# A change to a kernel

A Trainium2 kernel in raw Bass. Each change is traced through the code before it is run; then its result is given, and at the end why.

## The inputs

From the reference program:

~~~python
kernel_name = 'mk_sandwich_d1_jaxref_r8_52352d'
_drawn_inputs = setup_inputs
def setup_inputs(seed: int=0):
    np.random.seed(seed)
    _w = jnp.asarray
    def _L0_attn_setup():
        import jax, jax.numpy as jnp
        import numpy as np
        import math
        B, T, E = (2, 256, 256)
        G, QPG, D = (4, 4, 128)
        def sinusoidal_pe(t, d, dtype):
            pos = jnp.arange(t, dtype=jnp.float32)[:, None]
            i = jnp.arange(0, d, 2, dtype=jnp.float32)
            inv_freq = jnp.exp(-(jnp.log(10000.0) * i / d))
            ang = pos * inv_freq
            pe = jnp.zeros((t, d), dtype=jnp.float32)
            pe = pe.at[:, 0::2].set(jnp.sin(ang)).at[:, 1::2].set(jnp.cos(ang))
            return pe.astype(dtype)
        key = jax.random.key(seed)
        ks = jax.random.split(key, 6)
        s = lambda fan_in: 1.0 / math.sqrt(fan_in)
        return {'x': jax.random.normal(ks[0], (B, T, E), dtype=jnp.float32), 'wq': jax.random.uniform(ks[1], (E, G * QPG * D), jnp.float32, -s(E), s(E)), 'bq': jax.random.uniform(ks[2], (G * QPG * D,), jnp.float32, -s(E), s(E)), 'wkv': jax.random.uniform(ks[3], (E, 2 * G * D), jnp.float32, -s(E), s(E)), 'bkv': jax.random.uniform(ks[4], (2 * G * D,), jnp.float32, -s(E), s(E)), 'wo': jax.random.uniform(ks[5], (G * QPG * D, E), jnp.float32, -s(G * QPG * D), s(G * QPG * D))}
    _L0_attn_in = _L0_attn_setup()
    def _L0_ffn_setup():
        import jax, jax.numpy as jnp
        import numpy as np
        H = 256
        F = 176
        E = 64
        TOP_K = 6
        CAP = 64
        SCALE = 1.0
        F_SH = 2 * F
        B, S = (1, 256)
        key = jax.random.key(seed)
        ks = jax.random.split(key, 8)
        s = 0.02
        return {'hidden_states': jax.random.normal(ks[0], (B, S, H), jnp.float32), 'gate_w': jax.random.normal(ks[1], (E, H), jnp.float32) * s, 'w_gate': jax.random.normal(ks[2], (E, H, F), jnp.float32) * s, 'w_up': jax.random.normal(ks[3], (E, H, F), jnp.float32) * s, 'w_down': jax.random.normal(ks[4], (E, F, H), jnp.float32) * s, 'sh_gate': jax.random.normal(ks[5], (F_SH, H), jnp.float32) * s, 'sh_up': jax.random.normal(ks[6], (F_SH, H), jnp.float32) * s, 'sh_down': jax.random.normal(ks[7], (H, F_SH), jnp.float32) * s}
    _L0_ffn_in = _L0_ffn_setup()
    _d = {'L0_attn_x': _L0_attn_in['x'], 'L0_attn_wq': _L0_attn_in['wq'], 'L0_attn_bq': _L0_attn_in['bq'], 'L0_attn_wkv': _L0_attn_in['wkv'], 'L0_attn_bkv': _L0_attn_in['bkv'], 'L0_attn_wo': _L0_attn_in['wo'], 'L0_ffn_gate_w': _L0_ffn_in['gate_w'], 'L0_ffn_w_gate': _L0_ffn_in['w_gate'], 'L0_ffn_w_up': _L0_ffn_in['w_up'], 'L0_ffn_w_down': _L0_ffn_in['w_down'], 'L0_ffn_sh_gate': _L0_ffn_in['sh_gate'], 'L0_ffn_sh_up': _L0_ffn_in['sh_up'], 'L0_ffn_sh_down': _L0_ffn_in['sh_down']}
    _x0 = _d['L0_attn_x']
    _d['L0_attn_x'] = jax.random.normal(jax.random.fold_in(jax.random.key(seed), 1), (8, 512, 256), dtype=_x0.dtype)
    del _x0
    return _d
def setup_inputs(seed=0):
    import zlib
    import numpy as np
    out = dict(_drawn_inputs(seed))
    spreads = {}
    factors = {'L0_attn_bq': 2.822,
     'L0_ffn_gate_w': 3.506,
     'L0_ffn_w_gate': 2.861,
     'L0_ffn_w_up': 2.748,
     'L0_ffn_w_down': 2.758}
    for name, (base, spread) in spreads.items():
        noise = np.random.default_rng([zlib.crc32(name.encode()), seed]).standard_normal(out[name].shape)
        drawn = base * np.exp(spread * noise) if base else spread * noise
        out[name] = jnp.asarray(drawn.astype(out[name].dtype))
    for name, factor in factors.items():
        out[name] = (out[name] * factor).astype(out[name].dtype)
    return out
~~~

## The kernel

This version passes the check below. Parts that the changes do not touch are left out, as marked.

~~~python
from contextlib import ExitStack
import concourse.bass as bass
from concourse import mybir
F32 = mybir.dt.float32
F32R = mybir.dt.float32r
BF16 = mybir.dt.bfloat16
I32 = mybir.dt.int32
U32 = mybir.dt.uint32
ALU = mybir.AluOpType
ACT = mybir.ActivationFunctionType
AX = mybir.AxisListType.X
P = 128
TOP_K = 6
CAP = 64
# ... lines 15 to 17 left out
class Chan:
    def __init__(self, bank, full, taken):
        self.bank, self.full, self.taken = bank, full, taken
def build(nc, x, wq, bqT, wkv, bkvT, wo, gwT, w_in, w_out, sgT, suT, sdT, consts, out):
    NB, T, E = x.shape
    NQ = wq.shape[1] // P
    NG = wkv.shape[1] // (2 * P)
# ... lines 25 to 27 left out
    NE, F = 2 * w_in.shape[0], w_in.shape[4] // 2
    FS = sgT.shape[1]
    NT = NB * T
    FCH = [(f, min(P, FS - f)) for f in range(0, FS, P)]
    NF = len(FCH)
    HT = T // 2
# ... lines 34 to 37 left out
    SUMROWS = NT + TRASH
    S4 = float(P) ** -0.25
    N = NB * NQ
    NP = NE // 2
    LAST = NB - 1
    assert T == 512 and E == 256 and F % 2 == 0 and NE == 64 and NQ == 16 and NG == 4 and NF == 3
    table = nc.dram_tensor("token_table", [NT + 1, ROW], F32, kind="Internal").ap()
    x2_dram = nc.dram_tensor("x2_rows", [NT, E], F32, kind="Internal").ap()
# ... lines 46 to 49 left out
    table_rows = table[0:NT, :].rearrange("(b i p) e -> b p i e", p=P, i=TT)
    ffn_rows = sums[0:NT, :].rearrange("(b i p) e -> b p i e", p=P, i=TT)
    x2_runs = x2_dram.rearrange("(b p i) e -> b p i e", p=P, i=TT)
    sum_runs = [sums[a * SUMROWS:a * SUMROWS + NT, :].rearrange("(b p i) e -> b p i e", p=P, i=TT)
                for a in range(2)]
    out_runs = out.rearrange("b (p i) e -> b p i e", p=P)
    with ExitStack() as ctx:
        def sem(name):
            return ctx.enter_context(nc.semaphore(name))
# ... lines 59 to 61 left out
        def place(name, shape, dt):
            size = 4 if dt in (F32, F32R, I32, U32) else 2
            for n in shape[1:]:
                size *= n
            t = nc.alloc_sbuf_tensor_at(name, shape, dt, offset=at[0])
            at[0] += (size + 31) // 32 * 32
            return t
        weights_at = at[0]
        wq_h, wq_l = (place(f"wq_{s}", [P, EC, NQ * P], F32R) for s in "hl")
        wkv_h, wkv_l = (place(f"wkv_{s}", [P, EC, 2 * NG * P], F32R) for s in "hl")
        wkv_end = at[0]
        wo_h, wo_l = (place(f"wo_{s}", [P, NQ, E], F32R) for s in "hl")
        weights_end = at[0]
        sg_h, sg_l = (place(f"sg_{s}", [P, EC, FS], F32R) for s in "hl")
        su_h, su_l = (place(f"su_{s}", [P, EC, FS], F32R) for s in "hl")
        sd_h, sd_l = (place(f"sd_{s}", [P, NF, E], F32R) for s in "hl")
        gw = place("gw", [P, EC, 2, NE], F32R)
        ident = place("ident", [P, P], F32)
# ... lines 80 to 85 stand in the diff
        work_at = at[0]
        xn_h, xn_l = (place(f"xn_{s}", [P, EC, T], F32R) for s in "hl")
        k_both = place("k_both", [P, 2, 2, T], F32R)
        k_h, k_l = (k_both[:, s] for s in range(2))
        v_h, v_l = (place(f"v_{s}", [P, TT, NG * P], F32R) for s in "hl")
        heads_at = at[0]
        q_sum = place("q_sum", [P, T], F32)
        q_h, q_l = (place(f"q_{s}", [P, 2, T], F32R) for s in "hl")
        tri = [P * (i * (i + 1) // 2) for i in range(TT + 1)]
        prob = place("prob", [P, 2, tri[TT]], F32)
        PLACES = (3, 3, 2, 2)
        inv2 = [P * sum(PLACES[k] * (TT - k) for k in range(j)) for j in range(TT + 1)]
# ... lines 98 to 122 left out
        keys = place("keys", [P, CAP + T], F32)
# ... lines 124 to 128 left out
        zero_f = keys[:, CAP:CAP + ROW]
# ... lines 130 to 155 left out
        firsts = [place("firsts0", [P, NP // 2, CAP], F32)]
        assert at[0] <= weights_end
        at[0] = heads_end
        firsts.append(place("firsts1", [P, NP // 2, CAP], F32))
        assert at[0] <= stage_at
        at[0] = stage_at
        NX, ND = 8, 4
        dsum = [place(f"dsum{i}", [P, E], F32) for i in range(ND)]
        at[0] = stage_at
        gate_s, up_s = ([place(f"{n}{k}", [P, HT], F32) for k in range(2)] for n in ("gate_s", "up_s"))
        GATHERS_CLEAR = 4
        at[0] = tail_at + NX * ROW * 4 - 4 * HT * 4
        assert at[0] >= tail_at + GATHERS_CLEAR * ROW * 4
        sig_p, act_p = ([place(f"{n}{k}", [P, HT], F32) for k in range(2)] for n in ("sig_p", "act_p"))
        at[0] = tail_at
        xg = [place(f"xg{i}", [P, ROW], F32) for i in range(NX)]
        xt = [place(f"xt{i}", [P, EC, P], F32) for i in range(2)]
        logit_b = nc.alloc_sbuf_tensor_at("logit_b", [P, 2, NE + 2], F32, offset=at[0] - 2 * EC * P * 4)
# ... lines 174 to 182 stand in the diff
        idx_g = place("idx_g", [P, NP], I32)
        idx_s = place("idx_s", [P, NP], I32)
        after_experts = at[0]
        x2b_h, x2b_l = (place(f"x2b_{s}", [P, EC, HT], F32R) for s in "hl")
        ab_h, ab_l = (place(f"ab_{s}", [P, NF, HT], F32R) for s in "hl")
        sig_b = place("sig_b", [P, HT], F32)
        gated_b = place("act_b", [P, HT], F32)
        sig_t = place("sig_t", [P, HT], F32)
        gated_t = place("act_t", [P, HT], F32)
        mirror = place("mirror", [P, CAP], F32)
        list_t = place("list_t", [P, NE], F32)
        assert at[0] <= heads_end, (at[0], heads_end)
# ... lines 195 to 207 left out
        bank = {n: ctx.enter_context(nc.psum_tensor(f"bank_{n}", [P, 512], F32))
# ... lines 209 to 211 left out
        dma_const, dma_zero, dma_x = sem("dma_const"), sem("dma_zero"), sem("dma_x")
        dma_ident, dma_bias, dma_pe = sem("dma_ident"), sem("dma_bias"), sem("dma_pe")
        dma_wq = sem("dma_wq")
        dma_stage = [sem(f"dma_stage{i}") for i in range(3)]
        dma_x2, dma_rows, dma_x2in = sem("dma_x2"), sem("dma_rows"), sem("dma_x2in")
        dma_ffn = [sem(f"dma_ffn{k}") for k in range(2)]
        dma_firsts, dma_firsts_in = sem("dma_firsts"), sem("dma_firsts_in")
        dma_w = [sem(f"dma_w{s}") for s in range(NW)]
        dma_g = [sem(f"dma_g{i}") for i in range(NX)]
        dma_s, dma_out = [sem(f"dma_s{i}") for i in range(2)], sem("dma_out")
        dma_f = [sem(f"dma_f{b}") for b in range(NB)]
        zero_made = sem("zero_made")
        consts_made = sem("consts_made")
        split_high, split_low, rest_low = sem("split_high"), sem("split_low"), sem("rest_low")
        rest_made = sem("rest_made")
        exp_made, row_inv, prob_made = (sem(n) for n in ("exp_made", "row_inv", "prob_made"))
        pt_high, values_in = (sem(n) for n in ("pt_high", "values_in"))
        o_high, o_low, out_in, y0_out, y1_out = (
            sem(n) for n in ("o_high", "o_low", "out_in", "y0_out", "y1_out"))
        pos_high, pos_low = sem("pos_high"), sem("pos_low")
        xn_high, v_high, x2_high = sem("xn_high"), sem("v_high"), sem("x2_high")
        var_made, inv_made = sem("var_made"), sem("inv_made")
        x_normed, y_normed, x2_made, x2_normed = (
            sem(n) for n in ("x_normed", "y_normed", "x2_made", "x2_normed"))
        top_made, mask_made, router_exp, weights_made = (
            sem(n) for n in ("top_made", "mask_made", "router_exp", "weights_made"))
        tanh_raw = sem("tanh_raw")
        lists_made, dma_mirror = sem("lists_made"), sem("dma_mirror")
        tanh_made, gate_made, a_high, a_low = ([sem(f"{n}{k}") for k in range(2)]
                                               for n in ("tanh_made", "gate_made", "a_high", "a_low"))
# ... lines 242 to 247 stand in the diff
        same_made, target_made, second_made, same_in = (
            sem(f"e_{n}") for n in ("same_made", "target_made", "second_made", "same_in"))
        sum_dve, stats_made, bias_made, final_normed, final_made = (
            sem(n) for n in ("sum_dve", "stats_made", "bias_made", "final_normed", "final_made"))
        vec_step, pool_step = sem("vec_step"), sem("pool_step")
        ring = [Chan(bank[n], sem(f"{n}_full"), sem(f"{n}_taken")) for n in RING]
        BESIDE = {
            (0, 1): ("v", 0, 0), (1, 0): ("v", 0, 1), (3, 1): ("k", 1), (4, 2): ("v", 1, 0), (5, 2): ("v", 1, 1),
            (6, 1): ("x2t", 0), (6, 2): ("rt", 0), (7, 1): ("k", 2), (7, 2): ("mt", 0), (8, 0): ("gu", 0, 0),
            (8, 1): ("gu", 0, 1), (8, 2): ("gu", 0, 2), (9, 0): ("sd", 0), (9, 1): ("x2t", 1), (9, 2): ("rt", 1),
            (10, 0): ("mt", 1), (10, 1): ("gu", 1, 0), (10, 2): ("gu", 1, 1), (11, 0): ("k", 3),
            (11, 2): ("gu", 1, 2), (13, 1): ("sd", 1), (14, 0): ("tx", 0), (14, 1): ("tx", 1), (15, 0): ("k", 0)}
# ... lines 260 to 309 left out
        def o_parts(u):
            return [slice(0, T)] if u < N - 1 else [slice(0, HT), slice(HT, T)]
        def out_tiles(u):
            return (o_h[:], o_l[:]) if u < N - 1 else (q_h[:, 0, :], q_l[:, 0, :])
        def out_bank(u):
            return bank["o"] if u < N - 1 else use("out", u)[0]
# ... lines 316 to 347 left out
        LEFT = {step: Chan(bank[n], sem(f"{n}_gate_full"), sem(f"{n}_gate_taken"))
                for step, n in ((("gu", L1, 0, 0), "y0"), (("gu", L1, 0, 1), "y1"), (("gu", LAST, 1, 0), "o"))}
        def use(*step):
            if step in LEFT:
                c = LEFT[step]
                return c.bank, c.full, c.taken, 0
            u, place_ = divmod(USE[step], len(ring))
            c = ring[place_]
            return c.bank, c.full, c.taken, u
# ... lines 357 to 398 left out
        for k in range(2):
            for c in range(EC):
                src = stage[c][:, 0:2 * NG * P].rearrange("p (g two d) -> p g two d", two=2, d=P)
                hi, lo = (t[:, c, :].rearrange("p (g two d) -> p g two d", two=2, d=P) for t in (wkv_h, wkv_l))
                parts.append((c, src[:, :, k, :], hi[:, :, k, :], lo[:, :, k, :], (S4, 1.0)[k]))
        def wq_parts(k, first, end):
            for c in range(EC):
                cols = slice(k * n + first, k * n + end)
# ... lines 407 to 445 left out
        NZ = 16 * (-(-(2 * SUMROWS - NT) // ZERO_PER) + 1)
        def sync_program(sp):
            def load_piece(n):
# ... lines 449 to 452 left out
                for src, a, w, rowsn in sources:
                    dst = stage[i][0:rowsn, a:a + w]
                    if len(src.shape) == 3:
                        dst = dst.rearrange("p (c f) -> p c f", c=src.shape[1])
                    sp.dma_start(dst, src).then_inc(dma_stage[i], 16)
            def load_const(t, c0, n, landed):
                sp.dma_start(t, consts[:, c0:c0 + n]).then_inc(landed, 16)
            c0 = 2 * P + T + HT + 2
            mirror_in = consts[0:CAP, c0:c0 + CAP]
            sp.dma_start(xio[:], x_rows[0]).then_inc(dma_x, 16)
            load_piece(0)
            load_piece(1)
            load_const(ident[:], 0, P, dma_ident)
            sp.dma_start(bq_s[:], bqT).then_inc(dma_bias, 16)
            sp.dma_start(bkv_s[:], bkvT).then_inc(dma_bias, 16)
            quarter = NQ * P // 4
            for first, landed in ((0, dma_wq), (quarter, dma_stage[2])):
                src = wq[:, first:first + quarter].rearrange("(c p) n -> p c n", p=P)
                dst = stage[2][:].rearrange("p (c n) -> p c n", c=EC)[:, :, first:first + quarter]
                sp.dma_start(dst, src).then_inc(landed, 16)
                if not first:
                    load_const(pe_t[:], P, T, dma_pe)
# ... lines 475 to 480 stand in the diff
            zero_left, per, n0 = 2 * SUMROWS - NT, ZERO_PER, NT
            while zero_left:
                m = min(per, zero_left)
                if m >= P:
                    m = m // P * P
                    sp.dma_start(sums[n0:n0 + m, :].rearrange("(p r) e -> p r e", p=P),
                                 zero_f[:, 0:E].rearrange("p (o e) -> p o e", o=1).to_broadcast([P, m // P, E])
                                 ).then_inc(dma_zero, 16)
                else:
                    sp.dma_start(sums[n0:n0 + m, :], zero_f[0:m, 0:E]).then_inc(dma_zero, 16)
                n0 += m
                zero_left -= m
            sp.dma_start(table[NT:NT + 1, :], zero_f[0:1, 0:ROW]).then_inc(dma_zero, 16)
# ... lines 494 to 525 left out
            def load_pair(j):
# ... lines 527 to 530 left out
                for rows_ in (slice(0, SPREAD), slice(SPREAD, F2)):
# ... lines 532 to 542 left out
            sp.dma_start(mirror[0:CAP, :], mirror_in).then_inc(dma_mirror, 16)
# ... lines 544 to 550 left out
            sp.wait_ge(tok_made, 1)
            sp.dma_start(firsts_dram.rearrange("o (j c) -> (o j) c", c=CAP), tok2[0:NE:2, 0:CAP]
# ... lines 553 to 556 left out
            n = NP // 2 * CAP
# ... lines 558 to 562 left out
            for j in range(NW, NP):
                load_pair(j)
            sp.wait_ge(dma_x2, 16 * NB)
            for b in range(NB):
                sp.wait_ge(down_in, NP // NW * NW + 1 + b * 5 // 8)
# ... lines 568 to 570 left out
            def store_out(b, parts=1):
                for k in range(parts):
                    q = slice(TT // parts * k, TT // parts * (k + 1))
# ... lines 574 to 576 left out
            for copy in range(2):
                sp.wait_ge(dma_s[copy], 16 * (NP // 2))
# ... lines 579 to 587 left out
        def tensor_program(pe):
            def mm(o, l, r, start=False, stop=False):
                return pe.matmul(o, l, r, start=start, stop=stop, skip_group_check=True)
            def mm3(o, l, r, start):
                mm(o, l[0], r[0], start=start)
                mm(o, l[0], r[1])
                return mm(o, l[1], r[0], stop=True)
            def turn_x(b, c):
# ... lines 596 to 599 left out
                for i in range(TT):
                    last = pe.transpose(bk[:, i * P:(i + 1) * P], xio[:, i, c * P:(c + 1) * P], ident[:])
# ... lines 602 to 621 left out
            def make_v(b, half, s2):
# ... lines 623 to 626 left out
                views = [w[:, :, :].rearrange("p c (g two d) -> p c g two d", two=2, d=P)[:, :, g0:g0 + ng, 1, :]
# ... lines 628 to 641 left out
            def scores(n, i):
# ... lines 643 to 651 left out
                if i == 0:
                    mm(bk[:, 0:2 * P].rearrange("p (s k) -> p s k", s=2), q_h[:, r, 0:P], k_both[:, :, g % 2, 0:P],
                       start=True)
                    mm(bk[:, 0:P], q_l[:, r, 0:P], k_h[:, g % 2, 0:P], stop=True).then_inc(full, 1)
# ... lines 656 to 658 left out
            def turn(n, j):
# ... lines 660 to 664 left out
                for i in range(j, TT):
                    last = pe.transpose(bk[:, (i - j) * P:(i - j + 1) * P],
                                        prob[:, r, tri[i] + j * P:tri[i] + (j + 1) * P], ident[:])
# ... lines 668 to 692 left out
            def project_out(u):
# ... lines 694 to 698 left out
                for r in range(2):
# ... lines 700 to 702 left out
                    for i in range(2):
                        at_ = slice(r * HT + i * P, r * HT + (i + 1) * P)
                        last = mm3(bank[f"y{half}"][:, i * E:(i + 1) * E], [o_[:, at_] for o_ in out_tiles(u)],
                                   [w[:, h + r, :] for w in (wo_h, wo_l)], start=h == r == i == 0)
                last.then_inc(out_in, 1)
            def turn_x2(b, k):
# ... lines 709 to 711 left out
                for c in range(EC):
                    for i in range(2):
                        last = pe.transpose(bk[:, c * HT + i * P:c * HT + (i + 1) * P],
                                            rows[:, 2 * k + i, c * P:(c + 1) * P], ident[:])
                last.then_inc(full, 1)
            def route(b, k):
# ... lines 718 to 724 left out
                for i in range(2):
                    o_ = bk[:, 2 * i * NE:2 * (i + 1) * NE]
                    for c in range(EC):
                        xh, xl = (a[:, c, i * P:(i + 1) * P] for a in (x2h, x2l))
                        mm(o_, xh, gw[:, c, :, :].rearrange("p s n -> p (s n)"), start=c == 0)
                        last = mm(o_[:, 0:NE], xl, gw[:, c, 0, :], stop=c == EC - 1)
                last.then_inc(full, 1)
            def turn_mask(b, k):
# ... lines 733 to 735 left out
                for i in range(2):
                    last = pe.transpose(bk[0:NE, i * P:(i + 1) * P], mask[:, 2 * k + i, :], ident[:])
                last.then_inc(full, 1)
            def turn_last_masks():
# ... lines 740 to 742 left out
                for i in range(2):
                    last = pe.transpose(bk[:, i * P:(i + 1) * P], mask[:, 2 * i:2 * i + 2, :].rearrange("p l n -> p (l n)"), ident[:])
                last.then_inc(full, 1)
            def turn_lists():
# ... lines 747 to 749 left out
                mm(bk[0:CAP, 0:NE], first[NE:2 * NE, :], ident[NE:2 * NE, NE:2 * NE], start=True, stop=True
# ... lines 751 to 755 left out
                mm(bk[0:NE, 0:CAP], list_t[0:CAP, :], mirror[0:CAP, :], start=True, stop=True).then_inc(full, 1)
# ... lines 757 to 782 left out
            for n in range(WARM):
                mm(bank["o"][:, 0:E], zero_f[:, 0:P], zero_f[:, 0:E], start=True, stop=True)
# ... lines 785 to 787 left out
            for n in range(2):
                mm(bank["o"][:, 0:E], zero_f[:, 0:P], zero_f[:, 0:E], start=True, stop=True)
# ... lines 790 to 868 left out
            pe.wait_ge(var_made, VARS.index(("x2", LAST, 1)) + 1)
            gate_up(L1, 0, 1, (0,))
            route(LAST, 1)
            gate_up(L1, 0, 1, (1,))
            gate_up(LAST, 1, 0)
            turn_last_masks()
            shared_down(L1, 1)
            gate_up(LAST, 1, 1)
            gate_up(LAST, 1, 2)
            shared_down(L1, 0)
            gate_up(LAST, 0, 0)
            turn_lists()
# ... lines 881 to 890 stand in the diff
                bk = bank[f"y{j % 2}"]
                if j > 1:
                    pe.wait_ge(xt_made, j - 1)
                pe.wait_ge(dma_g[j % NX], 16 * (j // NX + 1))
                src = xg[j % NX][:, 0:E].rearrange("p (m c) -> p m c", c=EC)
                for c in range(EC):
                    last = pe.transpose(bk[:, c * P:(c + 1) * P], src[:, :, c], ident[:])
                last.then_inc(x_turned, 1)
            def expert_in(j):
                r, bk = j % 2, bank[f"s{j % 2}"]
                if j > 1:
                    pe.wait_ge(act_made, j - 1)
                pe.wait_ge(xt_made, j + 1)
                pe.wait_ge(dma_w[j % NW], 48 * (j // NW + 1))
                for u in range(2):
                    for c in range(EC):
                        last = mm(bk[u * CAP:(u + 1) * CAP, 0:2 * F], xt[r][:, c, u * CAP:(u + 1) * CAP],
                                  w_gu[j % NW][:, u, c, :], start=c == 0, stop=c == EC - 1)
                last.then_inc(gate_in, 1)
            def activations_turn(j):
                r, bk = j % 2, bank["of"[j % 2]]
# ... lines 912 to 915 left out
                for c in range(2):
                    last = pe.transpose(bk[0:F2, c * P:(c + 1) * P], src[:, :, c], ident[:])
                last.then_inc(act_turned, 1)
            def expert_out(j):
                r, bk = j % 2, bank[f"t{j % 2}"]
# ... lines 921 to 923 left out
                for u in range(2):
                    for c in range(2):
                        last = mm(bk[u * CAP:(u + 1) * CAP, 0:E], atr[r][0:F2, c, u * CAP:(u + 1) * CAP],
                                  w_dn[j % NW][0:F2, u, c, :], start=c == 0, stop=c == 1)
                last.then_inc(down_in, 1)
            def add_second(j):
                pe.wait_ge(same_made, j + 1)
                pe.wait_ge(second_made, j + 1)
                mm(bank[f"t{j % 2}"][0:CAP, 0:E], same[j % 2][CAP:2 * CAP, :], dsum[j % ND][CAP:2 * CAP, :], stop=True
# ... lines 933 to 936 left out
            for j in range(NP):
                if j + 1 < NP:
                    expert_in(j + 1)
                activations_turn(j)
                if j + 2 < NP:
# ... lines 942 to 945 left out
            add_second(NP - 1)
        def scalar_program(act):
# ... lines 948 to 1000 left out
            def y_out(b):
# ... lines 1002 to 1007 left out
                act.activation(rows[:, 0:2, 0:E], bank["y0"][:].rearrange("p (i e) -> p i e", i=2), ACT.Copy
# ... lines 1009 to 1193 left out
            def expert_turn(j):
                act.wait_ge(x_turned, j + 1)
                act.activation(xt[j % 2][:, :, :].rearrange("p c n -> p (c n)"), bank[f"y{j % 2}"][:, 0:EC * P],
                               ACT.Copy).then_inc(xt_made, 1)
            def expert_act(j):
                act.wait_ge(gate_in, j + 1)
                act.activation(ex[j % 2][:], bank[f"s{j % 2}"][:, 0:F], ACT.Tanh, scale=0.5).then_inc(gate_tanh, 1)
            def activations_turn(j):
                act.wait_ge(act_turned, j + 1)
                act.activation(atr[j % 2][0:F2, :, :].rearrange("p c n -> p (c n)"), bank["of"[j % 2]][0:F2, 0:2 * P],
                               ACT.Copy).then_inc(atr_made, 1)
            def expert_out(j):
# ... lines 1206 to 1208 left out
                act.activation(dsum[j % ND][CAP:2 * CAP, :], bank[f"t{j % 2}"][CAP:2 * CAP, 0:E], ACT.Copy
                               ).then_inc(second_made, 1)
            def first_out(j):
                act.wait_ge(same_in, j + 1)
                act.activation(dsum[j % ND][0:CAP, :], bank[f"t{j % 2}"][0:CAP, 0:E], ACT.Copy).then_inc(d_made, 1)
# ... lines 1214 to 1216 left out
            for j in range(NP):
                if j + 1 < NP:
                    expert_act(j + 1)
                activations_turn(j)
                if j + 2 < NP:
# ... lines 1222 to 1225 left out
            first_out(NP - 1)
# ... lines 1227 to 1231 left out
        def vector_program(dve):
            steps = [0]
            def done(instruction):
                steps[0] += 1
                instruction.then_inc(vec_step, 1)
                dve.wait_ge(vec_step, steps[0])
            def split(n):
                _, src, hi, lo, scale = parts[n]
                dve.wait_ge(split_high, n + 1)
                dve.scalar_tensor_tensor(out=lo, in0=src, scalar=scale, in1=plain(hi), op0=ALU.mult, op1=ALU.subtract
                                         ).then_inc(split_low, 1)
            def variance(sources, statt, mvt, nwt):
# ... lines 1244 to 1246 left out
                done(last)
# ... lines 1248 to 1250 left out
            def normed(o, s_, i):
                return dve.tensor_scalar(o, s_, mv[:, i, 0:1], nw[:, 0, i:i + 1], ALU.subtract, ALU.mult)
# ... lines 1253 to 1281 left out
            def position(step, bias):
# ... lines 1283 to 1286 left out
                dve.scalar_tensor_tensor(out=sum_of(step), in0=bk[:], scalar=bias, in1=pe_t[:], op0=ALU.add, op1=ALU.add
# ... lines 1288 to 1300 left out
            def narrow_rest(n):
                bk, full, _, u = use("s", n, 0)
                dve.wait_ge(full, u + 1)
                dve.tensor_tensor(prob[:, n % 2, 0:P], bk[:, P:2 * P], causal[:, T - P:T], ALU.add).then_inc(rest_made, 1)
            def maxima(n, i):
                bk, full, taken, u = use("s", n, i)
                r, w = n % 2, (i + 1) * P
                if i == 0:
                    dve.wait_ge(rest_made, n + 1)
                    dve.tensor_tensor_reduce(out=prob[:, r, 0:P], in0=bk[:, 0:P], in1=prob[:, r, 0:P],
                                             scale=-1.0, scalar=BIG, op0=ALU.add, op1=ALU.min,
# ... lines 1312 to 1314 left out
                dve.tensor_tensor_reduce(out=prob[:, r, tri[i]:tri[i + 1]], in0=bk[:, 0:w], in1=causal[:, T - w:T],
                                         scale=-1.0, scalar=BIG, op0=ALU.add, op1=ALU.min,
# ... lines 1317 to 1326 left out
            def output_low(u):
                g = u // 2 * 2 % NQ // QPG
                high, low = out_tiles(u)
                for cols in o_parts(u):
                    made = use("out", u)[2] if cols.start and u == N - 1 else o_low
                    dve.wait_ge(o_high, u + 1)
                    dve.scalar_tensor_tensor(out=low[:, cols], in0=out_bank(u)[:, cols],
                                             scalar=bkv_s[:, 2 * g + 1:2 * g + 2], in1=plain(high[:, cols]),
                                             op0=ALU.add, op1=ALU.subtract).then_inc(made, 1)
            def y_out(b):
# ... lines 1337 to 1341 left out
                dve.tensor_copy(rows[:, 2:4, 0:E], bank["y1"][:].rearrange("p (i e) -> p i e", i=2)).then_inc(y1_out, 1)
# ... lines 1343 to 1350 left out
            def route(b, k):
                bk, full, taken, u = use("rt", b, k)
                k2 = slice(2 * k, 2 * k + 2)
# ... lines 1354 to 1360 left out
                done(dve.tensor_copy(left[:, :, 0:NE], halves[:, :, 1, :]))
                dve.tensor_tensor(logits[:, :, 0:NE], halves[:, :, 0, :], left[:, :, 0:NE], ALU.add).then_inc(taken, 1)
# ... lines 1363 to 1365 left out
                done(last)
                dve.tensor_scalar(rmax[:, k2], top8[:, :, 2:3].rearrange("p i o -> p (i o)"), -1.0, None, ALU.mult
# ... lines 1368 to 1370 left out
                done(last)
                where = slice(k, TT, 2) if b == LAST else k2
                dve.tensor_scalar(mask[:, where, :], left[:, :, 0:NE], -BIG, None, ALU.is_equal).then_inc(mask_made, 1)
            def turn_mask(b, k):
                bk, full, taken, u = use("mt", b, k)
                k2 = slice(2 * k, 2 * k + 2)
# ... lines 1377 to 1379 left out
                dve.scalar_tensor_tensor(out=keys[0:NE, CAP + k * HT:CAP + (k + 1) * HT], in0=key_row[0:NE, :],
                                         scalar=float(NT - b * T - k * HT), in1=bk[0:NE, 0:HT],
                                         op0=ALU.add, op1=ALU.mult).then_inc(taken, 1)
# ... lines 1383 to 1385 left out
                done(dve.reciprocal(pinv[:, k2], psum_[:, k2]))
                for i in range(2):
                    o_ = rows[:, 2 * k + i, E:ROW]
                    last = dve.tensor_scalar(o_, o_, pinv[:, 2 * k + i:2 * k + i + 1], None, ALU.mult)
                last.then_inc(weights_made, 1)
            def pick(b, r):
# ... lines 1392 to 1395 left out
                o_, span = first[0:NE, 8 * r:8 * r + 8], keys[0:NE, :]
                done(dve.max(o_, span))
                if r < CAP // 8 - 1:
                    done(dve.match_replace(span, o_, span, 0.0))
                else:
                    done(dve.tensor_copy(keys[0:NE, 0:CAP], first[0:NE, :]))
            def turn_last_masks():
                bk, full, taken, u = use("mt", LAST, 0)
                dve.wait_ge(full, u + 1)
                dve.scalar_tensor_tensor(out=keys[:, CAP:CAP + HT], in0=key_row[:], scalar=lane_base[:, 0:1],
                                         in1=bk[:, 0:HT], op0=ALU.add, op1=ALU.mult).then_inc(taken, 1)
                dve.wait_ge(taken, u + 1)
            def pick_last():
                span = keys[:, 0:CAP + HT]
                for r in range(CAP // 8):
                    o_ = first[:, 8 * r:8 * r + 8]
                    found = dve.max(o_, span)
                    if r < CAP // 8 - 1:
                        done(found)
                        done(dve.match_replace(span, o_, span, 0.0))
# ... lines 1416 to 1421 left out
                dve.tensor_tensor(keys[0:NE, 0:CAP], first[0:NE, :], bk[0:NE, 0:CAP], ALU.max).then_inc(taken, 1)
# ... lines 1423 to 1425 left out
            def gate_silu(b, k, n):
# ... lines 1427 to 1430 left out
                done(dve.scalar_tensor_tensor(out=s_, in0=s_, scalar=1.0, in1=bk[0:fn, 0:HT], op0=ALU.add,
                                              op1=ALU.mult))
            def gate_up(b, k, n):
# ... lines 1434 to 1440 left out
                dve.scalar_tensor_tensor(out=ac[0:fn, :], in0=s_[0:fn, :], scalar=0.5,
                                         in1=bk[0:fn, HT:2 * HT], op0=ALU.mult, op1=ALU.mult).then_inc(taken, 1)
# ... lines 1443 to 1456 left out
            dve.memset(causal[:, 0:T - P], 0.0)
            dve.memset(logit[:, :, NE:NE + 2], BIG)
            dve.memset(keys[:, 0:CAP], 0.0)
            for k in range(2):
                dve.memset(lane_base[k * NE:(k + 1) * NE, :], float(NT - LAST * T - k * HT))
# ... lines 1462 to 1466 left out
            bk = bkv_s[:].rearrange("p (g two) -> p g two", two=2)[:, :, 0]
            dve.tensor_scalar(bk, bk, S4, None, ALU.mult)
            dve.tensor_scalar(bq_s[:], bq_s[:], S4, None, ALU.mult).then_inc(consts_made, 1)
            split(2)
            xn_split(0, 0)
            xn_split(0, 1)
            split(3)
            dve.wait_ge(consts_made, 1)
            split(4)
            split(5)
            dve.wait_ge(dma_pe, 16)
            make_k(0, 0)
            make_q(0)
# ... lines 1480 to 1486 stand in the diff
                if m == 2:
                    split(n_q + 1)
                taken_out(m - 1, 3)
                if has(m - 1):
                    inverse(m - 1, 0)
                if has(m - 2):
                    turned_low(m - 2, 1)
                if has(m):
                    maxima(m, 3)
                if m == 0:
                    for n in range(3):
                        split(n_o + n)
# ... lines 1499 to 1573 left out
            def y_block(i):
                return bank[f"y{i // 2}"][:, i % 2 * E:(i % 2 + 1) * E]
            def variance_half(blocks, k, statt, mvt):
                for i in half(k):
                    last = dve.bn_stats(statt[:, i, :], blocks(i))
                done(last)
# ... lines 1580 to 1582 left out
            def add_y(k):
                dve.wait_ge(inv_made, VARS.index(("y", LAST, k)) + 1)
                for i in half(k):
                    last = dve.scalar_tensor_tensor(out=xio[:, i, :], in0=y_block(i), scalar=nw[:, 0, i:i + 1],
                                                    in1=xio[:, i, :], op0=ALU.mult, op1=ALU.add)
                done(last)
            def norm_half(k):
                dve.wait_ge(inv_made, VARS.index(("x2", LAST, k)) + 1)
                for i in half(k):
                    last = dve.tensor_scalar(rows[:, i, 0:E], xio[:, i, :], mv2[:, i, 0:1], nw2[:, 0, i:i + 1],
                                             ALU.subtract, ALU.mult)
# ... lines 1594 to 1600 left out
                add_y(k)
                variance_half(lambda i: xio[:, i, :], k, stat2, mv2)
            dve.wait_ge(dma_rows, 16 * LAST)
            norm_half(0)
            gate_up(L1, 1, 2)
            norm_half(1)
            turn_x2(LAST, 0)
            gate_up(L1, 0, 2)
            turn_x2(LAST, 1)
            for k in range(2):
                route(LAST, k)
            turn_last_masks()
            dve.wait_ge(router_exp, 2 * LAST + 2)
# ... lines 1614 to 1638 stand in the diff
            s_, a_ = sig_p[r][0:fn, :], act_p[r][0:fn, :]
            dve.wait_ge(gates_out, step + 1)
            done(dve.tensor_tensor(s_, s_, gate_s[r][0:fn, :], ALU.mult))
            dve.wait_ge(gates_made, step)
            b2, k2, n2 = GATES[step - 2]
            dve.wait_ge(a_low[lane_of(b2, k2)], NF * nth(b2, k2) + n2 + 1)
            dve.tensor_tensor(a_, s_, up_s[r][0:fn, :], ALU.mult).then_inc(gates_made, 1)
            b, k, n_ = GATES[-1]
            bk, _, _, _ = use("gu", b, k, n_)
            lane_, fn_ = lane_of(b, k), FCH[n_][1]
            high, low, s_, made = lane(b, k)
            dve.wait_ge(gates_out, len(GATES))
            done(dve.scalar_tensor_tensor(out=s_[0:fn_, :], in0=s_[0:fn_, :], scalar=1.0, in1=bk[0:fn_, 0:HT], op0=ALU.add,
                                          op1=ALU.mult))
            dve.wait_ge(gates_made, len(GATES) - 1)
# ... lines 1654 to 1663 stand in the diff
                dve.wait_ge(a_low[lane_], NF * nth(b, k) + n)
                dve.tensor_tensor(low[0:fn, n, :], made_, plain(high[0:fn, n, :]), ALU.subtract).then_inc(a_low[lane_], 1)
            def targets(j):
                r, at_ = j % 2, slice(CAP, 2 * CAP)
                done(dve.tensor_reduce(twice[r][at_, :], same[r][at_, :], AX, ALU.max))
                dve.scalar_tensor_tensor(out=idx_s[at_, j:j + 1], in0=twice[r][at_, :], scalar=second[at_, 2, j:j + 1],
                                         in1=second[at_, 1, j:j + 1], op0=ALU.mult, op1=ALU.add
                                         ).then_inc(target_made, 1)
            def expert_act(j):
                r, bk = j % 2, bank[f"s{j % 2}"]
                gate, up = bk[:, 0:F], bk[:, F:2 * F]
                x_ = ex[r][:]
                dve.wait_ge(dma_g[j % NX], 16 * (j // NX + 1))
                for u in range(2):
                    q = slice(u * CAP, (u + 1) * CAP)
                    e = E + 2 * j + u
                    last = dve.tensor_scalar(half_w[r][q, :], xg[j % NX][q, e:e + 1], 0.5, None, ALU.mult)
# ... lines 1681 to 1683 left out
                dve.scalar_tensor_tensor(out=x_, in0=x_, scalar=1.0, in1=gate, op0=ALU.add, op1=ALU.mult)
                if j > 1:
                    dve.wait_ge(same_in, j - 1)
                at_ = slice(CAP, 2 * CAP)
                if not j:
                    dve.wait_ge(dma_firsts_in, 32)
                k, m = divmod(j, NP // 2)
                dve.tensor_scalar(same[r][at_, :], firsts[k][at_, m, :], second[at_, 0, j:j + 1], None,
                                  ALU.is_equal).then_inc(same_made, 1)
# ... lines 1693 to 1695 left out
                dve.scalar_tensor_tensor(out=ag[r][:], in0=x_, scalar=half_w[r][:], in1=up, op0=ALU.mult,
                                         op1=ALU.mult).then_inc(act_made, 1)
            for j in range(NP):
                expert_act(j)
                targets(j)
            def add_sums(b):
                dve.wait_ge(dma_f[b], 32)
                dve.tensor_tensor(fa[b][:], fa[b][:], fb[b][:], ALU.add).then_inc(sum_dve, 1)
# ... lines 1704 to 1712 left out
            def bias(b):
                dve.wait_ge(inv_made, len(VARS) + b + 1)
                dve.scalar_tensor_tensor(out=fnw[b][:, 1, :], in0=fmv[b % 2][:, :, 0:1].rearrange("p i o -> p (i o)"),
                                         scalar=-1.0, in1=fnw[b][:, 0, :], op0=ALU.mult, op1=ALU.mult
                                         ).then_inc(bias_made, 1)
            def residual_out(b, parts=1):
                for k in range(parts):
# ... lines 1720 to 1722 left out
                    q = slice(TT // parts * k, TT // parts * (k + 1))
                    dve.tensor_tensor(fa[b][:, q, :], fa[b][:, q, :], fx[b][:, q, :], ALU.add).then_inc(final_made, 1)
# ... lines 1725 to 1735 left out
            own = slice(TT // 2, TT)
            for k in range(TT)[own]:
                last = dve.tensor_scalar(fa[LAST][:, k, :], fa[LAST][:, k, :], fmv[LAST % 2][:, k, 0:1],
                                         fnw[LAST][:, 0, k:k + 1], ALU.subtract, ALU.mult)
            done(last)
            dve.wait_ge(final_normed, TT * LAST + TT // 2)
            for q in (slice(0, TT // 2), own):
                dve.tensor_tensor(fa[LAST][:, q, :], fa[LAST][:, q, :], fx[LAST][:, q, :], ALU.add).then_inc(final_made, 1)
        def gpsimd_program(pool):
            steps, variances = [0], [0]
            def done(instruction):
                steps[0] += 1
                instruction.then_inc(pool_step, 1)
                pool.wait_ge(pool_step, steps[0])
            def position(l_, h_, step):
                p_ = POS[step]
                pool.wait_ge(pos_high, p_ + 1)
                for cols in (slice(T - P, T), slice(0, T - P)):
# ... lines 1754 to 1759 left out
            def normalise(n, i):
# ... lines 1761 to 1763 left out
                pool.tensor_tensor(p_, p_, rinv[:, r, i:i + 1].to_broadcast([P, (i + 1) * P]), ALU.mult
                                   ).then_inc(prob_made, 1)
            def inverse_root(mvt, nwt, n):
# ... lines 1767 to 1769 left out
                done(pool.tensor_scalar(y, mvt[:, 0:n, 1:2].rearrange("p i o -> p (i o)"), EPS, None, ALU.add))
                pool.tensor_tensor(y, y, minus_half[:, 0:n], ALU.pow).then_inc(inv_made, 1)
            def inverse_root_half(mvt, nwt, k):
                variances[0] += 1
                pool.wait_ge(var_made, variances[0])
                q = slice(2 * k, 2 * k + 2)
                y = nwt[:, 0, q]
                done(pool.tensor_scalar(y, mvt[:, q, 1:2].rearrange("p i o -> p (i o)"), EPS, None, ALU.add))
                pool.tensor_tensor(y, y, minus_half[:, 0:2], ALU.pow).then_inc(inv_made, 1)
            def add_x(b):
                pool.wait_ge(dma_x, 16 * x_again(b))
                pool.wait_ge(y_normed, b + 1)
                pool.tensor_tensor(xio[:], xio[:], rows[:, :, 0:E], ALU.add).then_inc(x2_made, 1)
# ... lines 1783 to 1809 left out
            done(pool.memset(minus_half[:], -0.5))
# ... lines 1811 to 1858 left out
            def gate_product(step):
# ... lines 1860 to 1863 left out
                done(pool.tensor_tensor(s_, s_, gate_s[r][0:fn, :], ALU.mult))
                pool.tensor_tensor(a_, s_, up_s[r][0:fn, :], ALU.mult).then_inc(gates_made, 1)
# ... lines 1866 to 1883 left out
            done(pool.tensor_tensor(shift[:], mv[:, :, 0:1].rearrange("p i o -> p (i o)"), nw[:, 0, :], ALU.mult))
            pool.tensor_scalar(shift[:], shift[:], -1.0, None, ALU.mult).then_inc(shift_made, 1)
# ... lines 1886 to 1891 left out
            pool.wait_ge(gather_made, 1)
            pool.wait_ge(dma_rows, 16 * NB)
            pool.wait_ge(dma_zero, NZ)
            def gather(j):
# ... lines 1896 to 1900 left out
                pool.indirect_dma_start(
                    xg[j % NX][:], None, table, bass.IndirectOffsetOnAxis(idx_g[:, j:j + 1].bitcast(U32), 0)
                ).then_inc(dma_g[j % NX], 16)
            def scatter(j):
# ... lines 1905 to 1911 left out
                pool.indirect_dma_start(
                    sums, bass.IndirectOffsetOnAxis(idx_s[:, j:j + 1].bitcast(U32), 0), dsum[j % ND][:], None,
                    compute_op=ALU.add).then_inc(dma_s[j % 2], 16)
            for j in range(NX - 1):
                gather(j)
            for j in range(NP):
                if j + NX - 1 < NP:
# ... lines 1919 to 1938 left out
def shape_constants(T, d, NT, cap):
    import numpy as np
    half = T // 2
    pos = np.arange(T, dtype=np.float32)[:, None]
    i = np.arange(0, d, 2, dtype=np.float32)
    inv_freq = np.exp(-(np.log(np.float32(10000.0)) * i / np.float32(d))).astype(np.float32)
    ang = (pos * inv_freq).astype(np.float32)
    pe = np.zeros((T, d), np.float32)
    pe[:, 0::2], pe[:, 1::2] = np.sin(ang), np.cos(ang)
    ident = np.eye(d, dtype=np.float32)
    pe_t = (pe.T * np.float32(float(d) ** -0.25)).astype(np.float32)
    keys = np.broadcast_to(-np.arange(half, dtype=np.float32), (d, half))
    copy_of = (np.arange(d) // 2 % 2 * (NT + 2 * cap)).astype(np.float32)
    copy_at = np.stack([copy_of, copy_of + NT], axis=1).astype(np.float32)
# ... lines 1953 to 1959 stand in the diff
    n, e, f = both.shape
    return both.reshape(n // 2, 2, e // 2, 2, f).transpose(0, 2, 1, 3, 4)
def pairs_out(w_down):
    n, f, e = w_down.shape
    return w_down.reshape(n // 2, 2, f // 2, 2, e).transpose(0, 2, 1, 3, 4)
def kernel(**inputs):
    import numpy as np
    import concourse.bacc as bacc
    from concourse.bass_utils import run_bass_kernel_spmd
    a = {k: np.asarray(v) for k, v in inputs.items()}
    x = a["L0_attn_x"]
    B, T, E = x.shape
    nq = a["L0_attn_wq"].shape[1] // P
    arrays = {
# ... lines 1974 to 1985 left out
        "consts": shape_constants(T, P, B * T, CAP),
    }
    arrays = {k: np.ascontiguousarray(v) for k, v in arrays.items()}
    nc = bacc.Bacc("TRN2", target_bir_lowering=False, num_devices=1,
                    dynamic_dma_scratch_size=8192)
    args = [nc.dram_tensor(f"in_{k}", v.shape, mybir.dt.from_np(v.dtype), kind="ExternalInput").ap()
            for k, v in arrays.items()]
    out = nc.dram_tensor("out_0", x.shape, F32, kind="ExternalOutput").ap()
# ... lines 1994 to 1996 left out
~~~

## The check

Each version is built for the chip and then run in the instruction-level simulator with its race detector on. The run must end, and the outputs must be finite and agree with the reference within bounds. A version can fail by a data race, a semaphore race, a deadlock, NaN or inf, wrong values, a read of memory that it has not written, or a refusal by the build. The simulator fills memory that was never written with NaN and refuses most reads of bytes that still belong to an earlier tile.

## Change 1, to the kernel above

~~~diff
--- before.py
+++ after.py
@@ -80,6 +80,7 @@
         pe_t = place("pe_t", [P, T], F32)
         key_row = place("key_row", [P, HT], F32)
         copy_at = place("copy_at", [P, 2], F32)
+        slot_row = place("slot_row", [P, CAP], F32)
         causal = place("causal", [P, T], F32)
         bq_s = place("bq_s", [P, NQ], F32)
         bkv_s = place("bkv_s", [P, 2 * NG], F32)
@@ -174,9 +175,9 @@
         ex = [place(f"ex{i}", [P, F], F32) for i in range(2)]
         half_w = [place(f"half_w{i}", [P, 1], F32) for i in range(2)]
         ag = [place(f"ag{i}", [P, F], F32) for i in range(2)]
-        tok2 = place("tok2", [P, 2 * CAP], F32)
-        sct2 = place("sct2", [P, 2 * CAP], F32)
-        aside2 = place("aside2", [P, 2 * CAP], F32)
+        tok2 = place("tok2", [P, CAP], F32)
+        sct2 = place("sct2", [P, CAP], F32)
+        aside2 = place("aside2", [P, CAP], F32)
         second = place("second", [P, 3, NP], F32)
         same = [place(f"same{i}", [P, CAP], F32) for i in range(2)]
         twice = [place(f"twice{i}", [P, 1], F32) for i in range(2)]
@@ -242,6 +243,7 @@
         shift_made, sums_inverted, gather_made = sem("shift_made"), sem("sums_inverted"), sem("gather_made")
         tok_made, gates_out, gates_made = (sem(n) for n in ("tok_made", "gates_out", "gates_made"))
         slots_made, slots_turned, index_made = sem("slots_made"), sem("slots_turned"), sem("index_made")
+        aside_made = sem("aside_made")
         x_turned, xt_made, gate_in, gate_tanh, half_made, act_made, act_turned, atr_made, down_in, d_made = (
             sem(f"e_{n}") for n in ("x_turned", "xt_made", "gate_in", "gate_tanh", "half_made", "act_made",
                                     "act_turned", "atr_made", "down_in", "d_made"))
@@ -475,6 +477,7 @@
             load_const(causal[:, T - P:T], P + T + HT, P, dma_const)
             load_const(key_row[:], P + T, HT, dma_const)
             load_const(copy_at[:], 2 * P + T + HT, 2, dma_const)
+            load_const(slot_row[:], consts.shape[1] - CAP, CAP, dma_const)
             for n in range(3, 6):
                 load_piece(n)
             sp.wait_ge(zero_made, 1)
@@ -881,10 +884,16 @@
             gate_up(LAST, 0, 1)
             gate_up(LAST, 0, 2)
             pe.wait_ge(use("gu", LAST, 1, 0)[2], 1)
+            def turn_slots(k, t):
+                for u in range(2):
+                    last = mm(bank["o"][u * CAP:(u + 1) * CAP, k * NP:(k + 1) * NP], t[0:NE, :], ident[0:NE, u:NE:2],
+                              start=True, stop=True)
+                return last
+            pe.wait_ge(tok_made, 1)
+            turn_slots(0, tok2).then_inc(slots_turned, 1)
             pe.wait_ge(slots_made, 1)
-            pe.transpose(bank["o"][:, 0:NE], tok2[0:NE, :], ident[0:NE, 0:NE])
-            pe.transpose(bank["o"][:, NE:2 * NE], sct2[0:NE, :], ident[0:NE, 0:NE])
-            pe.transpose(bank["o"][:, 2 * NE:3 * NE], aside2[0:NE, :], ident[0:NE, 0:NE]).then_inc(slots_turned, 1)
+            turn_slots(1, sct2)
+            turn_slots(2, aside2).then_inc(slots_turned, 1)
             shared_down(LAST, 1)
             shared_down(LAST, 0)
             def expert_turn(j):
@@ -1480,7 +1489,7 @@
             split(6)
             split(7)
             make_q(1)
-            dve.wait_ge(dma_const, 3 * 16)
+            dve.wait_ge(dma_const, 4 * 16)
             def even_step(m):
                 quiet_step(m, 0)
                 taken_out(m - 1, 2)
@@ -1614,25 +1623,18 @@
             dve.reciprocal(pinv[:], psum_[:]).then_inc(sums_inverted, 1)
             pick_last()
             key = keys[0:NE, 0:CAP]
-            slot = key_row[0:NE, 0:2 * CAP]
-            for u in range(2):
-                at_ = slice(u * CAP, (u + 1) * CAP)
-                tok = dve.tensor_scalar(tok2[0:NE, at_], key, -1.0, float(NT), ALU.mult, ALU.add)
-                if not u:
-                    tok.then_inc(tok_made, 1)
-                last = dve.scalar_tensor_tensor(out=aside2[0:NE, at_], in0=key, scalar=0.0, in1=slot[:, at_],
-                                                op0=ALU.is_equal, op1=ALU.mult)
-            done(last)
+            slot = slot_row[0:NE, :]
+            dve.tensor_scalar(tok2[0:NE, :], key, -1.0, float(NT), ALU.mult, ALU.add).then_inc(tok_made, 1)
+            dve.scalar_tensor_tensor(out=aside2[0:NE, :], in0=key, scalar=0.0, in1=slot, op0=ALU.is_equal,
+                                     op1=ALU.mult).then_inc(aside_made, 1)
+            turned = bank["o"][:, 0:3 * NP].rearrange("p (k j) -> p k j", k=3)
+            dve.wait_ge(slots_turned, 1)
+            dve.tensor_copy(idx_g[:], turned[:, 0, :]).then_inc(gather_made, 1)
+            dve.wait_ge(aside_made, 1)
             done(dve.scalar_tensor_tensor(out=sct2[0:NE, :], in0=tok2[0:NE, :], scalar=copy_at[0:NE, 0:1],
                                           in1=aside2[0:NE, :], op0=ALU.add, op1=ALU.subtract))
             dve.scalar_tensor_tensor(out=aside2[0:NE, :], in0=sct2[0:NE, :], scalar=copy_at[0:NE, 1:2],
                                      in1=slot, op0=ALU.subtract, op1=ALU.add).then_inc(slots_made, 1)
-            dve.wait_ge(slots_turned, 1)
-            turned = bank["o"][:, 0:3 * NE].rearrange("p (k j two) -> p k j two", k=3, two=2)
-            for u in range(2):
-                at_ = slice(u * CAP, (u + 1) * CAP)
-                last = dve.tensor_copy(idx_g[at_, :], turned[at_, 0, :, u])
-            last.then_inc(gather_made, 1)
             step = len(GATES) - 2
             b, k, n = GATES[step]
             r, fn = step % 2, FCH[n][1]
@@ -1654,10 +1656,11 @@
             dve.wait_ge(a_low[lane_], NF * nth(b, k))
             dve.scalar_tensor_tensor(out=made[0:fn_, :], in0=s_[0:fn_, :], scalar=0.5, in1=bk[0:fn_, HT:2 * HT],
                                      op0=ALU.mult, op1=ALU.mult).then_inc(gates_made, 1)
-            dve.tensor_copy(idx_s[0:CAP, :], turned[0:CAP, 1, :, 0])
+            dve.wait_ge(slots_turned, 2)
+            dve.tensor_copy(idx_s[0:CAP, :], turned[0:CAP, 1, :])
             at_ = slice(CAP, 2 * CAP)
-            dve.tensor_copy(second[at_, 0:2, :], turned[at_, 0:2, :, 1])
-            dve.tensor_scalar(second[at_, 2, :], turned[at_, 2, :, 1], -1.0, None, ALU.mult).then_inc(index_made, 1)
+            dve.tensor_copy(second[at_, 0:2, :], turned[at_, 0:2, :])
+            dve.tensor_scalar(second[at_, 2, :], turned[at_, 2, :], -1.0, None, ALU.mult).then_inc(index_made, 1)
             dve.wait_ge(index_made, 1)
             for made_, fn, n in ((a_, fn, n), (made[0:fn_, :], fn_, n_)):
                 dve.wait_ge(a_high[lane_], NF * nth(b, k) + n + 1)
@@ -1953,7 +1956,8 @@
     causal = np.where(np.arange(d)[None, :] > np.arange(d)[:, None], MASKED, 0.0).astype(np.float32)
     mirror = np.zeros((d, cap), np.float32)
     mirror[np.arange(cap), cap - 1 - np.arange(cap)] = 1.0
-    return np.ascontiguousarray(np.concatenate([ident, pe_t, keys, causal, copy_at, mirror], axis=1))
+    slot_row = -(np.arange(cap)[None, :] + cap * (np.arange(d) % 2)[:, None]).astype(np.float32)
+    return np.ascontiguousarray(np.concatenate([ident, pe_t, keys, causal, copy_at, mirror, slot_row], axis=1))
 def pairs_in(w_gate, w_up):
     import numpy as np
     both = np.concatenate([w_gate, w_up], axis=2)
~~~

### Trace

1. Hunks in order.
- `slot_row` placed, [P, 64] F32, 256 bytes, before `causal`; later addresses move.
- `tok2`, `sct2`, `aside2` go from [P, 128] to [P, 64], 256 bytes less each.
- Semaphore `aside_made` added.
- SP loads `slot_row` from the last 64 columns of `consts`, on `dma_const`.
- PE: three transposes into bank `o` become `turn_slots(0, tok2)` after `tok_made`, then `turn_slots(1, sct2)` and `turn_slots(2, aside2)` after `slots_made`; `slots_turned` reaches 2.
- DVE `dma_const` wait 48 becomes 64.
- DVE: one token op, one aside op, `idx_g` copied early, then `sct2` and the final `aside2`.
- DVE: wait `slots_turned` 2, then `idx_s` and `second` from the new layout.
- Host: `slot_row` appended to the constants.

2. Constant layout. Widths are 128 ident, 512 pe_t, 256 keys, 128 causal, 2 copy_at, 64 mirror, 64 slot_row, total 1154. `consts.shape[1] - CAP` is 1090. `mirror_in` starts at c0 = 256+512+256+2 = 1026 and ends at 1090, so both slices are right. The 256 bytes per partition are SP-loaded into a tile with its own place. `load_const(... landed)` adds 16. Printed loads on `dma_const` are causal, key_row, copy_at, slot_row: four, so 64 is the full total. A wait of 64 needs all four whole, which also meets the warning that partial sums of DMAs sharing a semaphore prove nothing. Waits on this semaphore in left-out lines cannot be examined.

3. Slot values. The old code had `key_row[0:NE, 0:2*CAP]` = -(0..127), and kept column u*64+c only for expert 2j+u. The new row is -(c + 64*(e%2)). Expert 0, c=5: -5 both ways. Expert 33, c=10: -(10+64) = -74, and the old column 64+10 held -74. Expert 63, c=63: -127 both ways. Equal.

4. Do the matmuls select the right experts? `mm(bank["o"][u*CAP:(u+1)*CAP, k*NP:(k+1)*NP], t[0:NE, :], ident[0:NE, u:NE:2])`: stationary is [64, 64], moving [64, 32], output [64, 32]. Out[c, j] = sum over e of t[e, c]*ident[e, 2j+u] = t[2j+u, c]. For u=1, j=31 the expert is 63, landing on partition 64+c, column 31. The old view `turned[at_, 0, :, u]` gave the same element. All t rows 0..63 are written before the waits. The products are integer times 1 or 0, with magnitudes around 8400 at most, exact in fp32 storage. `turn_lists` already moves such keys through the same F32 matmul. Operands start at partition 0, and outputs at 0 and 64, as in `expert_in`. Legal.

5. PSUM bits. Every `turn_slots` matmul has start=True. Does k=1 destroy the k=0 columns? The Trainium skill's PSUM page says that the start flag clears the bits over bank and written quadrants, not the data, and unwritten bytes keep their values. No slot group adds to an open one: each group is one matmul. Columns 0..31, 32..63, 64..95 are disjoint. The token columns survive until `second[at_, 0:2, :]` reads them. Both u outputs use row tile 0..63 and different column tiles, so the row-tile collision does not arise.

6. Does PE write bank `o` while DVE reads it? DVE: `wait_ge(slots_turned, 1)`, `tensor_copy(idx_g[:], turned[:, 0, :])`, then `wait_ge(aside_made, 1)`, the `sct2` op under `done`, then the op that increments `slots_made`. PE writes k=1 only after `slots_made`. The copy precedes two DVE datapath instructions, one fully waited for, and the Trainium skill describes VectorE as a strict FIFO whose held-up next op starts after the pipe drains; the second op's completion therefore follows the copy's PSUM read. After the second group, DVE waits for 2, which only the last k=2 matmul supplies. The first increment comes from the earlier group and cannot happen twice, so the threshold 1 is met by one increment only and 2 by both. Matmuls finish in program order, so an increment on u=1 covers u=0.

7. Does DVE read another user of bank `o` while k=1,2 are written? The gate code between `slots_made` and `slots_turned` 2 reads `bk` of `GATES[-1]`. The old transposes overwrote bank `o` before that code too, so a live gate result there would already have been lost; the read is of another bank. The earlier tenant, gate (LAST,1,0), is closed by the retained `pe.wait_ge(use("gu", LAST, 1, 0)[2], 1)`. The first later printed writer is `activations_turn(0)`, needing `ag[0]`, produced by a DVE op after the index copies; its wait lines are left out.

8. Same-engine dependencies. `aside2` is written with `aside_made`, and `sct2` reads it only after that wait. `tok2` is covered too: `slots_turned` 1 follows PE's `tok_made` wait. The final op reads `sct2` after `done`, and rewrites `aside2` after its reader completed. `slot_row` was landed by step 2. `second` is written after 2.

9. Deadlock? DVE now stops on `slots_turned` 1 before making `slots_made`. PE reaches `turn_slots(0)` after the gate waits and `tok_made`, neither of which depends on later DVE work that the old code could have done: the old DVE also stopped on `slots_turned` right after `slots_made`. PE then stops on `slots_made`, which DVE supplies after the copy and `aside_made`. No printed line makes another engine need `slots_made`. No cycle. `tok_made` still serves SP's `tok2[0:NE:2, 0:CAP]`, in range for the narrower tile.

10. Gathers start earlier. Could they overwrite `xg` aliases still in use? Before `gather_made`, the PE and DVE work dropped is only `sct2`, `aside2` and their transposes, none in the `xg` bytes. All earlier gate and router work stays ahead on both queues. The gates in `sig_p`/`act_p` lie at `xg[4]` and up; gather's waits are left out and unchanged, and `assert at[0] >= tail_at + GATHERS_CLEAR * ROW * 4` keeps the first four clear. `idx_g` is complete at its increment.

11. Space and aliases. The total grows 256 bytes before `work_at`; lines forming it are left out, so no sum. Past `tok2`, `x2b`, `ab`, `mirror`, `list_t` move 768 bytes down relative to the head tiles. The asserted end at `heads_end` gets looser. Could `x2b` now meet a live head tile? `tail_at` and the intervening tiles are left out, so it stays an unseen risk. `firsts1` moves with `heads_end`; whether `stage_at` moves with it is also unseen.

12. Weighing. Values, counts and orders close in the printed lines. The riskiest new access is the early `idx_g` read of bank `o` beside the later PE writes; `pe.wait_ge(slots_made, 1)` closes it. Remaining doubt is the shifted overlays and the 256-byte growth. The forecast is a pass.

Verdict before the run: it passes the check (chance of passing: 84 in 100).

### Result

The version passed the check. It also gave the right result on a Trainium2 chip.

## Why change 1 passed

A near version failed with a semaphore race:

~~~text
SemaphoreRace: DVE (I-6724) waits for semaphore $100 dma_const >= 48, which can be met by SP (I-239) (incremented it to 16), SP (I-240) (incremented it to 32), SP (I-241) (incremented it to 48) and also by SP (I-240) (incremented it to 32), SP (I-241) (incremented it to 48), SP (I-242) (incremented it to 64): on hardware the wait may pass after either.
~~~

From that version to this one:

~~~diff
--- before.py
+++ after.py
@@ -1490,5 +1490,5 @@
             split(7)
             make_q(1)
-            dve.wait_ge(dma_const, 3 * 16)
+            dve.wait_ge(dma_const, 4 * 16)
             def even_step(m):
                 quiet_step(m, 0)
~~~

The added `load_const(slot_row[:], ..., dma_const)` makes four loads of 16 on one semaphore: `causal`, `key_row`, `copy_at`, `slot_row`, 64 in all. Nothing printed orders their completions. `dve.wait_ge(dma_const, 4 * 16)` equals that total, so it passes only when every load has landed.

The near version keeps `3 * 16`. Its message says 48 can be met by I-239, I-240, I-241, or by I-240, I-241, I-242. Those are four SP increments of 16, and any three reach 48. The ids match the four loads in number and engine; their pairing in issue order is likely. A wait of 48 could therefore pass with one constant missing, for example part of `causal`. In the original kernel three loads made 48 the full total, which protected the same line.

The rule comes from the message and from the Trainium skill's DMA page: only the full count proves that the data landed, and DMAs in flight together on one semaphore can fill each other's count. The near version on a chip: not run.

The slot path also holds. `turn_slots(0, tok2)` follows `tok_made`, the second group follows `slots_made`, and each expert 2j+u lands at partition u*64+c, column j. Those start flags clear bits, not the token columns.

The trace in hindsight. The forecast was right. Step 2 decided the point that the near version tests: it counted four loads on `dma_const`, matched them to 64, and noted that partial sums prove nothing.

Step 7 says "the read is of another bank" of the last gate's result; the ring's banks and `GATES` are left out, so this was a guess, though the old transposes did overwrite bank `o` ahead of that read. Steps 10 and 11 also leaned on left-out lines, for the gather's waits and for the overlays. The pass and the right chip result settle the doubts over the 256-byte growth and the 768-byte shift for this program. Step 12 ranked the early `idx_g` read as riskiest; the near run concerns the constant count instead.

To carry over. When a change adds a DMA to a semaphore that other unordered DMAs share, recount every increment and check that each wait meant to cover them all asks for the new full total.
